# A change to a kernel

A Trainium2 kernel in Tile for eight cores. Each change is traced through the code before it is run; then its result is given, and at the end why.

## The inputs

From the reference program:

~~~python
kernel_name = 'mk_perceiver_d1_seqx_r8_67f90d'
~~~

The reference program's inputs, by name, type and shape, before any split over the cores:

~~~text
x: bfloat16 [128, 32, 128]
ctx_1024: bfloat16 [128, 257, 128]
fside_SxS2_0: bfloat16 [32, 257]
L0_attn_Wq: bfloat16 [128, 128]
L0_attn_bq: bfloat16 [128]
L0_attn_Wk: bfloat16 [128, 128]
L0_attn_bk: bfloat16 [128]
L0_attn_Wv: bfloat16 [128, 128]
L0_attn_bv: bfloat16 [128]
L0_attn_Wo: bfloat16 [128, 128]
L0_attn_bo: bfloat16 [128]
L0_ffn_gate_w: bfloat16 [128, 8]
L0_ffn_w1: bfloat16 [8, 128, 256]
L0_ffn_b1: bfloat16 [8, 256]
L0_ffn_w2: bfloat16 [8, 256, 128]
L0_ffn_b2: bfloat16 [8, 128]
L0_ffn_ln_g: bfloat16 [8, 128]
L0_ffn_ln_b: bfloat16 [8, 128]
~~~

## The kernel

This version passes the check below. Parts that the changes do not touch are left out, as marked.

~~~python
# ... lines 1 to 4 stand in the diff
import concourse.tile as tile
from concourse import mybir
BF = mybir.dt.bfloat16
F32 = mybir.dt.float32
AF = mybir.ActivationFunctionType
ALU = mybir.AluOpType
AX = mybir.AxisListType
NB = 16
L = 32
S = 257
D = 128
H = 16
E = 8
NTB = 4
SCALE = 1.0 / float(np.sqrt(8.0))
def input_shard_spec():
    sh = ("core_a", "core_b", "hbm")
    return {"x": (sh, None, None), "ctx_1024": (sh, None, None)}
def _consts():
    p = np.arange(128)
    cols = {}
    cols["I"] = np.eye(128)
    blk8 = ((p[:, None] % 64) // 8 == np.arange(8)[None, :]).astype(np.float32)
    cols["blk8x"] = np.repeat(blk8[:, :, None], 32, axis=2).reshape(128, 256)
    blk4 = ((p[:, None] % 32) // 8 == np.arange(4)[None, :]).astype(np.float32)
    cols["blk4x"] = np.repeat(blk4[:, :, None], 32, axis=2).reshape(128, 128)
    cols["R4"] = (p[:, None] == 32 * np.arange(4)[None, :]).astype(np.float32)
    cols["ones"] = np.ones((128, 128))
    n_first = sum(v.shape[1] for v in cols.values())
    rep = np.zeros((128, 4, 4, 32))
    for b in range(4):
        for r in range(4):
            rep[32 * b + np.arange(32), b, r, np.arange(32)] = 1
    cols["Irep"] = rep.reshape(128, 512)
    n = np.arange(32)[None, :]
    m = (p % 32)[:, None]
    delta = (n - m).astype(np.float64)
    cols["decay"] = np.where(delta < 0, 0.0, np.maximum(delta, 1.0) ** -0.25)
    cols["maskV"] = (p[:, None] // 32 == (np.arange(32) // 8)[None, :]).astype(np.float32)
    cols["hsel"] = np.tile((p[:, None] // 32 == np.arange(4)[None, :]).astype(np.float32), (1, 16))
    cols["C"] = np.eye(128) - 1.0 / 128
    off, o = {}, 0
    arrs = []
    for k, v in cols.items():
        off[k] = (o, v.shape[1])
# ... lines 50 to 77 stand in the diff
            return K[0:n, o + lo:o + (w if hi is None else hi)]
        xs = cp.tile([128, NTB, D], BF, name="xs")
        V = cp.tile([128, NB, 2, D], BF, name="V")
        Vt = cp.tile([16, D], BF, name="Vt")
        Vz = cp.tile([128, NB, D], BF, name="Vz")
        fst = cp.tile([32, S], BF, name="fst")
        Wq = cp.tile([128, D], BF, name="Wq")
        Wk = cp.tile([128, D], BF, name="Wk")
        Wv = cp.tile([128, D], BF, name="Wv")
        Wo = cp.tile([128, D], BF, name="Wo")
        brow = cp.tile([128, 4, D], BF, name="brow")
        gw = cp.tile([128, E], BF, name="gw")
        w1 = cp.tile([128, E, 2 * D], BF, name="w1")
        b1 = cp.tile([128, E, 2 * D], BF, name="b1")
        w2 = cp.tile([128, E, 2, D], BF, name="w2")
        b2 = cp.tile([1, E, D], BF, name="b2")
        b2z = cp.tile([128, E, D], BF, name="b2z")
        lng = cp.tile([128, E, D], BF, name="lng")
        lnb = cp.tile([128, D], BF, name="lnb")
        wEb = cp.tile([128, NTB, 128], BF, name="wEb")
        ev.memset(Vz[:], 0.0)
        pw = cp.tile([128, E], F32, name="pw")
        eg.memset(pw[:], -0.5)
        xr = xflat.rearrange("(t p) d -> p t d", p=128)
        es_.dma_start(out=xs[:, 0], in_=xr[:, 0])
        ea.dma_start(out=K[:, 0:nfirst], in_=cdram[:, 0:nfirst])
        def load_ctx(eng, b0, b1_):
            eng.dma_start(
                out=V[:, b0:b1_, :, :],
                in_=ctx[b0:b1_, 0:256, :].rearrange("b (p c) d -> p b c d", c=2),
            )
        load_ctx(ea, 0, 2)
        load_ctx(es_, 2, 4)
        es_.dma_start(out=fst[:], in_=fs[:, :])
        es_.dma_start(out=Vt[:], in_=ctx[:, 256, :])
        es_.dma_start(out=xs[:, 1:], in_=xr[:, 1:])
        load_ctx(es_, 4, 8)
        load_ctx(es_, 8, 12)
        for j in range(4):
            es_.dma_start(out=Vz[32 * j:32 * j + 1, j:NB:4, :], in_=ctx[j:NB:4, 256, :].unsqueeze(0))
        load_ctx(es_, 12, 16)
        es_.dma_start(out=K[:, nfirst:], in_=cdram[:, nfirst:])
        es_.dma_start(out=Wq[:], in_=ins["L0_attn_Wq"][:, :])
        es_.dma_start(out=Wk[:], in_=ins["L0_attn_Wk"][:, :])
        es_.dma_start(out=Wv[:], in_=ins["L0_attn_Wv"][:, :])
        es_.dma_start(out=Wo[:], in_=ins["L0_attn_Wo"][:, :])
        es_.dma_start(out=gw[:], in_=ins["L0_ffn_gate_w"][:, :])
        es_.dma_start(out=w2[:], in_=ins["L0_ffn_w2"][:, :, :].rearrange("e (p c) d -> p e c d", c=2))
        es_.dma_start(out=b2[:], in_=ins["L0_ffn_b2"][:, :].unsqueeze(0))
        es_.dma_start(out=w1[:], in_=ins["L0_ffn_w1"][:, :, :].rearrange("e d f -> d e f"))
        es_.dma_start(out=lng[:], in_=ins["L0_ffn_ln_g"][:, :].partition_broadcast(128))
        I = k("I")
        ones = k("ones")
        scr = nc.dram_tensor("scr", [NTB, H, 128, 8], F32)
        If32 = cp.tile([128, 128], F32, name="If32")
        gwf = cp.tile([128, E], F32, name="gwf")
        x1 = cp.tile([128, NTB, D], F32, name="x1")
        x2 = cp.tile([128, NTB, D], F32, name="x2")
        xtT = cp.tile([128, NTB, D], BF, name="xtT")
        wE = cp.tile([128, NTB, E], F32, name="wE")
        wET = cp.tile([128, NTB, D], BF, name="wET")
        mT = cp.tile([128, 2, L], BF, name="mT")
        m256 = cp.tile([128, L], BF, name="m256")
        KT = cp.tile([128, NB, 2, 128], BF, name="KT")
        KTt = cp.tile([128, 16], BF, name="KTt")
        qT = cp.tile([128, NTB, 128], BF, name="qT")
        Qb = cp.tile([128, NB, 8, L], BF, name="Qb")
        w2c = cp.tile([128, E, 2, D], BF, name="w2c")
        VbX = cp.tile([128, NTB, 4, 4, 36], BF, name="VbX")
        osb = cp.tile([128, NTB, D], BF, name="osb")
        every = cp.tile([128, 8, NTB, D], BF, name="every")
        def psb(name, shape, dt_, tag):
            return pp.tile(shape, dt_, name=name, tag=tag, bufs={"s": 3, "nd": 3, "b": 2}[tag])
        def ln_stats(src, tag):
            st = wp.tile([128, 6], F32, name="st" + tag, tag="st" + tag)
            mv = wp.tile([128, 2], F32, name="mv" + tag, tag="mv" + tag)
            rs = wp.tile([128, 1], F32, name="rs" + tag, tag="rs" + tag)
            ev.bn_stats(st[:], src)
            ev.bn_aggr(mv[:], st[:])
            eg.tensor_scalar(rs[:], mv[:, 1:2], 1e-5, None, ALU.add)
            eg.tensor_tensor(rs[:], rs[:], pw[:, 0:1], ALU.pow)
# ... lines 159 to 162 left out
        def late_loads():
            for i, nme in enumerate(("bq", "bk", "bv", "bo")):
                es_.dma_start(out=brow[0:1, i, :], in_=ins["L0_attn_" + nme][:].unsqueeze(0))
            es_.dma_start(out=lnb[0:E, :], in_=ins["L0_ffn_ln_b"][:, :])
        Ets, EMts = {}, {}
        def q_stats(ts):
            n = len(ts)
            mv = wp.tile([128, 4, 2], F32, name="mvq%d" % ts[0], bufs=1)
            rs = wp.tile([128, 4], F32, name="rsq%d" % ts[0], bufs=1)
            for i, t in enumerate(ts):
                st = wp.tile([128, 6], F32, name="stq")
                ev.bn_stats(st[:], xs[:, t, :])
                ev.bn_aggr(mv[:, i, :], st[:])
            eg.tensor_scalar(rs[:, 0:n], mv[:, 0:n, 1], 1e-5, None, ALU.add)
            eg.tensor_tensor(rs[:, 0:n], rs[:, 0:n], pw[:, 0:n], ALU.pow)
            return [(t, mv[:, i, 0:1], rs[:, i:i + 1]) for i, t in enumerate(ts)]
        def q_norm(t, mean, rstd):
            xq = wp.tile([128, D], BF, name="xq", bufs=4)
            ev.tensor_scalar(xq[:], xs[:, t, :], mean, rstd, ALU.subtract, ALU.mult)
            return t, xq
        def q_build(t, xq, eng):
            pq = psb("pq", [128, 128], BF, "b")
            et.transpose(pq[:], xq[:], I)
            ev.tensor_copy(qT[:, t, :], pq[:])
            for jj in range(2):
                eng.tensor_tensor(
                    Qb[:, 4 * t + 2 * jj:4 * t + 2 * jj + 2, :, :],
                    qT[:, t, 64 * jj:64 * jj + 64].rearrange("p (b l) -> p b l", b=2).unsqueeze(2).to_broadcast([128, 2, 8, L]),
                    k("blk8x").rearrange("p (h l) -> p h l", h=8).unsqueeze(1).to_broadcast([128, 2, 8, L]),
                    ALU.mult,
                )
        def pre_k(t, j2):
            pk = psb("pk", [128, 2, 2, 128], BF, "nd")
            for jj in range(2):
                for c in range(2):
                    et.transpose(pk[:, jj, c, :], V[:, 4 * t + 2 * j2 + jj, c, :], I)
            (ea.copy if j2 == 0 else ev.tensor_copy)(KT[:, 4 * t + 2 * j2:4 * t + 2 * j2 + 2, :, :], pk[:])
        def masks():
            pm = psb("pm", [128, 2, L], BF, "b")
            for c in range(2):
                et.transpose(pm[:, c, :], fst[:, c:256:2], k("I", 0, 32, 32))
            ev.tensor_copy(mT[:], pm[:])
            pm2 = psb("pm2", [128, L], F32, "b")
            et.matmul(pm2[:], lhsT=fst[:, 256:257].to_broadcast([32, 128]), rhs=k("I", 0, 32, 32), start=True, stop=True)
            ev.tensor_copy(m256[:], pm2[:])
            pkt = psb("pkt", [128, 16], BF, "b")
            et.transpose(pkt[:], Vt[:], k("I", 0, 16, 16))
            ev.tensor_copy(KTt[:], pkt[:])
        def tail(t):
            Et = wp.tile([128, 2, 256], BF, name="Et")
            for r in range(2):
                rr = slice(64 * r, 64 * r + 64)
                pst = psb("pst", [128, 512], F32, "s")
                for j in range(4):
                    b = 4 * t + j
                    et.matmul(pst[32 * j:32 * j + 32, 0:256], lhsT=KTt[rr, b:b + 1].to_broadcast([64, 32]), rhs=Qb[rr, b, :, :],
                              start=True, stop=True, tile_position=(64 * r, 32 * j))
                ea.activation(Et[:, r, :], pst[:, 0:256], AF.Exp, scale=SCALE)
            EMt = wp.tile([128, 2, 256], BF, name="EMt")
            eg.tensor_tensor(
                EMt[:].rearrange("p r (h l) -> p (r h) l", h=8), Et[:].rearrange("p r (h l) -> p (r h) l", h=8),
                m256[:].unsqueeze(1).to_broadcast([128, H, L]), ALU.mult)
            Ets[t], EMts[t] = Et, EMt
        nmdn, nds, ExMs = {}, {}, {}
        def scores(b):
            Ex = bp.tile([128, 2, 2, 256], BF, name="Ex")
            EM = bp.tile([128, 2, 2, 256], BF, name="EM")
            pss = [psb("ps%d" % r, [128, 2, 256], F32, "s") for r in range(2)]
            for c in range(2):
                for r in range(2):
                    rr = slice(64 * r, 64 * r + 64)
                    et.matmul(pss[r][:, c, :], lhsT=KT[rr, b, c, :], rhs=Qb[rr, b, :, :], start=True, stop=True)
            for r in range(2):
                ea.activation(Ex[:, r], pss[r][:], AF.Exp, scale=SCALE)
                (eg if (b % 4 == 1 and r == 1) else ev).tensor_tensor(
                    EM[:, r].rearrange("p c (h l) -> p c h l", h=8),
                    Ex[:, r].rearrange("p c (h l) -> p c h l", h=8),
                    mT[:].unsqueeze(2).to_broadcast([128, 2, 8, L]), ALU.mult)
            ExMs[b] = (Ex, EM)
        def av(b):
            t, j = b // 4, b % 4
            jj = j % 2
            if jj == 0:
                nds[b // 2] = psb("nd", [128, 2, 2, 128], F32, "nd")
            nd = nds[b // 2]
# ... lines 248 to 253 stand in the diff
                        lh = slice(128 * (g % 2), 128 * (g % 2) + 128)
                        if s < 2:
                            rhs = (EM, Ex)[q][:, g // 2, s, lh]
                            lhsT = V[:, b, s, r] if q == 0 else ones[:, 0:32]
                        else:
                            rhs = (EMt, Et)[q][:, g // 2, lh]
                            lhsT = Vz[:, b, r] if q == 0 else k("R4", j, j + 1).to_broadcast([128, 32])
                        et.matmul(nd[r, jj, q, :], lhsT=lhsT, rhs=rhs, start=(s == 0), stop=(s == 2), tile_position=(0, 32 * g))
        def evac(t, j2):
            if j2 == 0:
                nm = wp.tile([128, 4, 4, L], BF, name="nm")
                dn = wp.tile([128, 4, 4, L], BF, name="dn")
                nmdn[t] = (nm, dn)
            nm, dn = nmdn[t]
            nd = nds.pop(2 * t + j2)
            blk = k("blk4x").rearrange("p (h l) -> p h l", h=4)
            ea.copy(
                dn[:, :, 2 * j2:2 * j2 + 2, :].rearrange("p h b l -> p b h l"),
                nd[:, :, 1, :].rearrange("p j (h l) -> p j h l", h=4))
            ev.tensor_tensor(
# ... lines 274 to 280 stand in the diff
                    for q in q_stats([1, 2, 3]):
                        qst[q[0]] = q
                elif b == 2:
                    for q in range(1, 4):
                        qst[q] = q_norm(*qst[q])
                elif b in (3, 5, 7):
                    q_build(*qst[(b - 1) // 2], eg)
                    if b == 3:
# ... lines 289 to 299 stand in the diff
                if t + 1 < NTB:
                    if j == 0:
# ... lines 302 to 312 stand in the diff
                et.matmul(po[:, 128 + h4:144:4], lhsT=dn[:, h4, :, :].rearrange("p b l -> p (b l)"), rhs=k("R4"), start=True, stop=True)
            for h4 in range(4):
                et.matmul(po[:, 0:128], lhsT=nm[:, h4, :, :].rearrange("p b l -> p (b l)"), rhs=I, start=(h4 == 0), stop=(h4 == 3))
            rd = wp.tile([128, H], F32, name="rd")
            ev.reciprocal(rd[:], po[:, 128:144])
            o1 = wp.tile([128, H, 8], F32, name="o1")
# ... lines 319 to 343 stand in the diff
                et.matmul(pqk[:, i, :], lhsT=brow[:, i, :], rhs=ones, start=False, stop=True)
            qk = wp.tile([128, 2, 128], BF, name="qk")
            ev.tensor_copy(qk[:], pqk[:])
            Kb = wp.tile([128, 4, 8, L], BF, name="Kb")
            for jh in range(2):
                (ev if jh == 0 or t == NTB - 1 else eg).tensor_tensor(
                    Kb[:, 2 * jh:2 * jh + 2],
                    qk[:, 1, 64 * jh:64 * jh + 64].rearrange("p (b l) -> p b l", b=2).unsqueeze(2).to_broadcast([128, 2, 8, L]),
                    k("blk8x").rearrange("p (h l) -> p h l", h=8).unsqueeze(1).to_broadcast([128, 2, 8, L]),
                    ALU.mult)
            pv = psb("pv", [128, 4, 128], F32, "b")
            for j in range(4):
                et.matmul(pv[:, j, :], lhsT=xnT[:, j, :, :].rearrange("p r l -> p (r l)"), rhs=Wv[:], start=True, stop=False)
                et.matmul(pv[:, j, :], lhsT=ones, rhs=brow[:, 2, :], start=False, stop=True)
# ... lines 358 to 364 stand in the diff
            for g2 in range(2):
                for j in range(4):
                    for r in range(2):
# ... lines 368 to 381 stand in the diff
                    et.matmul(pnd[32 * j:32 * j + 32, g, :], lhsT=ED[:, g, j, :], rhs=VbX[:, t, j, g, :], start=True, stop=True, tile_position=(0, 32 * j))
            rdb = wp.tile([128, 4, 4], F32, name="rdb")
            ev.reciprocal(rdb[:], pnd[:, :, 32:36])
            o2 = wp.tile([128, 4, 4, 8], BF, name="o2")
# ... lines 386 to 412 stand in the diff
            ev.tensor_copy(sc[:], pg[:])
            mx = wp.tile([128, 8], F32, name="mx")
            ev.max(mx[:], sc[:])
            dl = wp.tile([128, 1], F32, name="dl")
            ev.tensor_tensor(dl[:], mx[:, 0:1], mx[:, 1:2], ALU.subtract)
            th = wp.tile([128, 1], F32, name="th")
            ea.activation(th[:], dl[:], AF.Tanh, scale=0.5)
            a_ = wp.tile([128, 1], F32, name="a_")
            ev.tensor_scalar(a_[:], th[:], -0.5, 0.5, ALU.mult, ALU.add)
            m1 = wp.tile([128, E], F32, name="m1")
            ev.tensor_scalar(m1[:], sc[:], mx[:, 0:1], th[:], ALU.is_ge, ALU.mult)
            m2 = wp.tile([128, E], F32, name="m2")
# ... lines 425 to 436 stand in the diff
                for ee in range(2):
                    e = 2 * e2 + ee
                    for c in range(2):
# ... lines 440 to 446 stand in the diff
                pz = psb("pz", [128, 4, D], F32, "nd")
                et.matmul(pz[:], lhsT=xtT[:, t, :], rhs=k("C").unsqueeze(1).to_broadcast([128, 4, 128]), start=True, stop=False)
                et.matmul(pz[:], lhsT=ones, rhs=b2z[:, es, :], start=False, stop=False)
                for e4 in range(4):
                    e = 4 * hf + e4
                    for c in range(2):
                        et.matmul(pz[:, e4, :], lhsT=hT[:, e, c, :], rhs=w2c[:, e, c, :], start=False, stop=(e4 == 3 and c == 1))
                sq = wp.tile([128, 4, D], BF, name="sq")
# ... lines 455 to 498 stand in the diff
                inc = cc.remote_dma_broadcast_einops(every[:, :, t0:t1], osb[:, t0:t1, :], remote_sem=recv, repeat="R p t d -> S p R t d")
# ... lines 500 to 544 stand in the diff
~~~

## The check

Each version is built for the chip and then run in the instruction-level simulator with its race detector on. The run must end, and the outputs must be finite and agree with the reference within bounds. A version can fail by a data race, a semaphore race, a deadlock, NaN or inf, wrong values, a read of memory that it has not written, or a refusal by the build. The simulator fills memory that was never written with NaN and refuses most reads of bytes that still belong to an earlier tile. Tile gives a tile its slot at its first write; tiles of one tag take their slots in the order in which the code first writes them, while other ready work may be reordered; a deadlock over slots is found when the kernel is built.

## Change 1, to the kernel above

~~~diff
--- before.py
+++ after.py
@@ -1,4 +1,3 @@
-import heapq
 import numpy as np
 import ml_dtypes
 import concourse.bass as bass
@@ -50,28 +49,268 @@
         o += v.shape[1]
         arrs.append(v.astype(np.float32))
     return np.concatenate(arrs, axis=1).astype(ml_dtypes.bfloat16), off, n_first
-class Pin:
-    def __init__(self, tc, eng, name, on):
-        self.tc, self.eng, self.name, self.on = tc, eng, name, on
+SLOT_LAT = {"vector": 0.14, "scalar": 0.2, "gpsimd": 0.08, "tensor": 0.2}
+TB_BIAS = 6.0
+class Recorder:
+    def __init__(self, tc):
+        self.tc, self.ops, self.tiles, self.tb, self.cut = tc, [], {}, 0, True
+    def split(self):
+        self.cut = True
+    def add(self, eng, calls, dur, lat, reads, writes, kind=None):
+        self.ops.append(dict(eng=eng, calls=calls, dur=dur, lat=lat, reads=reads, writes=writes, tb=self.tb, kind=kind, pin=True))
+    def barrier_op(self, eng, fn, reads):
+        self.split()
+        self.add(eng, [fn], 0.3, 3.0, [region(r) for r in reads], [], "send")
+    def record(self, name, eng, attr, args, kw):
+        aps = [(i, v) for i, v in list(enumerate(args)) + list(kw.items()) if hasattr(v, "ap") and hasattr(v, "tensor")]
+        outs = [v for i, v in aps if i in ("out", 0) or i == "accum_out"]
+        ins = [v for i, v in aps if not (i in ("out", 0) or i == "accum_out")]
+        f = getattr(eng, attr)
+        call = lambda: f(*args, **kw)
+        reads, writes = [region(v) for v in ins], [region(v) for v in outs]
+        if name == "tensor" and attr == "matmul" and not kw.get("start", True):
+            reads = reads + writes
+        dur, lat = cost(name, attr, args, kw, outs, ins)
+        kind = None
+        if name == "scalar" and attr == "activation":
+            fn = str(args[2])
+            kind = "exp" if "Exp" in fn else "gelu" if "Gelu" in fn else None
+        if name == "tensor" and not self.cut and self.ops and self.ops[-1]["eng"] == "tensor":
+            o = self.ops[-1]
+            o["calls"].append(call)
+            o["dur"] += dur
+            o["reads"] += reads
+            o["writes"] += writes
+        else:
+            self.add(name, [call], dur + (0.1 if name == "tensor" else 0.0), lat, reads, writes, kind)
+        self.cut = False
+    def schedule(self):
+        ops = self.ops
+        n = len(ops)
+        preds = [set() for _ in range(n)]
+        hist = {}
+        touch = {}
+        last_exp, last_dma = [], {}
+        for i, o in enumerate(ops):
+            for regs, wr in ((o["reads"], False), (o["writes"], True)):
+                for r in regs:
+                    for (j, r2, w2) in hist.get(r[0], ()):
+                        if j != i and (wr or w2) and overlap(r, r2):
+                            preds[i].add(j)
+            for regs, wr in ((o["reads"], False), (o["writes"], True)):
+                for r in regs:
+                    hist.setdefault(r[0], []).append((i, r, wr))
+                    touch.setdefault(r[0], set()).add(i)
+            if o["kind"] == "exp":
+                last_exp.append(i)
+        exp_src = {r[0] for i in last_exp for r in ops[i]["reads"]}
+        feeds = [i for i, o in enumerate(ops) if o["eng"] == "tensor" and any(r[0] in exp_src for r in o["writes"])]
+        gelu_src = {r[0] for o in ops if o["kind"] == "gelu" for r in o["reads"]}
+        for i, o in enumerate(ops):
+            if o["kind"] == "gelu":
+                preds[i].update(last_exp)
+            if o["eng"] == "tensor" and any(r[0] in gelu_src for r in o["writes"]):
+                preds[i].update(feeds)
+            if o["kind"] == "load":
+                if o["eng"] in last_dma:
+                    preds[i].add(last_dma[o["eng"]])
+                last_dma[o["eng"]] = i
+        succ = [[] for _ in range(n)]
+        for i in range(n):
+            for j in preds[i]:
+                succ[j].append(i)
+        def edge(j, i):
+            if ops[j]["kind"] == "load" and ops[i]["kind"] == "load" and ops[j]["eng"] == ops[i]["eng"]:
+                return 0.0
+            if ops[j]["kind"] == "exp" and ops[i]["kind"] == "gelu":
+                return 0.0
+            if ops[j]["eng"] == ops[i]["eng"] and ops[j]["eng"] in ("tensor",):
+                return 0.0
+            return ops[j]["lat"]
+        bl = [0.0] * n
+        for i in range(n - 1, -1, -1):
+            bl[i] = ops[i]["dur"] + max([edge(i, k) + bl[k] for k in succ[i]] or [0.0])
+        prio = [bl[i] + TB_BIAS * (NTB - 1 - ops[i]["tb"]) for i in range(n)]
+        npred = [len(p) for p in preds]
+        ready = [0.0] * n
+        cand = {}
+        for i in range(n):
+            if npred[i] == 0:
+                cand.setdefault(ops[i]["eng"], set()).add(i)
+        first, remaining, cap, held = {}, {}, {}, {}
+        for name, idx in touch.items():
+            if name in self.tiles:
+                tag, bufs = self.tiles[name]
+                cap[tag] = bufs
+                held.setdefault(tag, [0.0] * bufs)
+                remaining[name] = len(idx)
+        alloc, endt = set(), {}
+        free, order, dma_free = {}, [], 0.0
+        table = None
+        done = 0
+        while done < n:
+            best = None
+            for e, cs in cand.items():
+                fe = free.get(e, 0.0)
+                eb = None
+                for i in cs:
+                    t = max(fe, ready[i])
+                    ok = True
+                    need = {}
+                    for r in ops[i]["writes"]:
+                        if r[0] in self.tiles and r[0] not in alloc:
+                            need.setdefault(self.tiles[r[0]][0], set()).add(r[0])
+                    for tag, names in need.items():
+                        h = sorted(held[tag])
+                        if len(h) < len(names):
+                            ok = False
+                            break
+                        t = max(t, h[len(names) - 1])
+                    if not ok:
+                        continue
+                    key = (t if t > fe + 1e-9 else fe, -prio[i], i)
+                    if eb is None or key < eb[0]:
+                        eb = (key, t, i, need)
+                if eb and (best is None or eb[0] < best[0]):
+                    best = eb + (e,)
+            assert best is not None, "no instruction can be issued"
+            _, t, i, need, e = best
+            o = ops[i]
+            cand[e].discard(i)
+            for tag, names in need.items():
+                for nm in names:
+                    held[tag].remove(min(held[tag]))
+                    alloc.add(nm)
+            dur = o["dur"]
+            if o["kind"] in ("exp", "gelu") and table != o["kind"]:
+                dur += 1.3 if table else 0.0
+                table = o["kind"]
+            end = t + dur
+            free[e] = end
+            fin = end + o["lat"]
+            if o["kind"] in ("load", "dma"):
+                dma_free = max(dma_free, end + 0.2) + o["xfer"]
+                fin = dma_free + o["lat"]
+            o["t"] = t
+            order.append(i)
+            for nm in {r[0] for r in o["reads"] + o["writes"]}:
+                if nm in remaining:
+                    remaining[nm] -= 1
+                    endt[nm] = max(endt.get(nm, 0.0), fin)
+                    if remaining[nm] == 0:
+                        held[self.tiles[nm][0]].append(endt[nm])
+            for k in succ[i]:
+                lt = edge(i, k)
+                ready[k] = max(ready[k], (fin if lt == o["lat"] else end + lt))
+                npred[k] -= 1
+                if npred[k] == 0:
+                    cand.setdefault(ops[k]["eng"], set()).add(k)
+            done += 1
+        self.span = max(free.values())
+        for i in order:
+            for c in ops[i]["calls"]:
+                r = c()
+                if ops[i]["kind"] != "send":
+                    self.tc.keep_in_program_order(r)
+def region(ap):
+    name = ap.tensor.name
+    pairs = ap.ap
+    if "DRAM" in str(ap.space).upper():
+        span = sum(abs(st) * (c - 1) for st, c in pairs)
+        return (name, 0, 1, ap.offset, ap.offset + span + 1)
+    F = 1
+    for d in ap.tensor.shape[1:]:
+        F *= d
+    span = sum(abs(st) * (c - 1) for st, c in pairs[1:])
+    step = max(1, pairs[0][0] // F)
+    p0, f0 = ap.offset // F, ap.offset % F
+    return (name, p0, p0 + step * (pairs[0][1] - 1) + 1, f0, f0 + span + 1)
+def overlap(a, b):
+    return a[1] < b[2] and b[1] < a[2] and a[3] < b[4] and b[3] < a[4]
+def free_elems(ap):
+    n = 1
+    for _, c in ap.ap[1:]:
+        n *= c
+    return n
+def is_psum(ap):
+    return "PSUM" in str(ap.space).upper()
+def cost(name, attr, args, kw, outs, ins):
+    if attr == "dma_start":
+        return 0.45, 0.9
+    n = max(free_elems(v) for v in outs + ins) if outs + ins else 1
+    wide = any(str(v.dtype).endswith("32") for v in outs + ins)
+    ps = any(is_psum(v) for v in outs + ins)
+    lat = SLOT_LAT[name]
+    if name == "vector":
+        if attr == "reciprocal":
+            return (8 * n + 60) / 960, lat
+        if attr in ("tensor_reduce", "bn_stats"):
+            return (n + 60) / 960, lat
+        if attr == "memset":
+            return n / 1900 + 0.01, lat
+        return ((n + 120) if ps else (n + 60) if wide else (n / 2 + 58)) / 960, lat
+    if name == "scalar":
+        return (n + 61) / 1200, lat
+    if name == "gpsimd":
+        if "pow" in str(args):
+            return 0.35 + 0.158 * n, lat
+        if attr == "memset":
+            return n / 1150, lat
+        if attr == "tensor_copy":
+            return n / 1000 + 0.1, lat
+        return 2.1e-3 * n + 0.1 if attr == "tensor_tensor" else 0.18, lat
+    nn = free_elems(outs[0])
+    lhsT = kw.get("lhsT", ins[0] if ins else None)
+    kk, mm = lhsT.ap[0][1], free_elems(lhsT)
+    par = (4 if kk <= 32 else 2 if kk <= 64 else 1) * (4 if mm <= 32 else 2 if mm <= 64 else 1)
+    if par >= 8 and "tile_position" not in kw:
+        par = 1
+    if "tile_position" not in kw and mm <= 64:
+        par = 1
+    f = 4 if str(lhsT.dtype).endswith("float32") else 1
+    return max(0.012, nn * 0.65e-3 * f / par), lat
+class Rec:
+    def __init__(self, R, eng, name):
+        self.R, self.eng, self.name = R, eng, name
     def __getattr__(self, attr):
-        f = getattr(self.eng, attr)
-        def g(*a, **k):
-            r = f(*a, **k)
-            return self.tc.keep_in_program_order(r) if self.name in self.on else r
-        return g
+        if attr == "dma_start":
+            def dma(out, in_):
+                R = self.R
+                kind = "load" if "DRAM" in str(in_.space).upper() and "scr" not in in_.tensor.name else "dma"
+                R.split()
+                R.add(self.name, [lambda: self.eng.dma_start(out=out, in_=in_)], 0.45, 0.9, [region(in_)], [region(out)], kind)
+                nb = 1
+                for _, c in out.ap:
+                    nb *= c
+                R.ops[-1]["xfer"] = nb * 2 / 180e3 if kind == "load" else 0.9
+                R.split()
+            return dma
+        return lambda *a, **k: self.R.record(self.name, self.eng, attr, a, k)
+class RecPool:
+    def __init__(self, R, pool, name, bufs):
+        self.R, self.pool, self.name, self.bufs = R, pool, name, bufs
+    def tile(self, shape, dt_, name, tag=None, bufs=None):
+        kw = {}
+        if tag is not None:
+            kw["tag"] = tag
+        if bufs is not None:
+            kw["bufs"] = bufs
+        t = self.pool.tile(shape, dt_, name=name, **kw)
+        self.R.tiles[t[:].tensor.name] = ((self.name, tag or name), bufs or self.bufs)
+        return t
 def kernel(tc, ins, outs):
     nc = tc.nc
-    everything = ("vector", "scalar", "gpsimd", "tensor", "sync")
-    on = set(everything)
-    ev, ea, eg, et, es_ = (Pin(tc, getattr(nc, n), n, on) for n in ("vector", "scalar", "gpsimd", "tensor", "sync"))
+    R = Recorder(tc)
+    ev, ea, eg, et, es_ = (Rec(R, getattr(nc, n), n) for n in ("vector", "scalar", "gpsimd", "tensor", "sync"))
     x, ctx, fs = ins["x"], ins["ctx_1024"], ins["fside_SxS2_0"]
     out = outs[0]
     carr, coff, nfirst = _consts()
     cdram = nc.inline_tensor(carr, name="consts")
     xflat = x[:, :, :].flatten_outer_dims()
     oflat = out[:, :, :].flatten_outer_dims()
-    with tc.sbuf_pool(name="const", bufs=1) as cp, tc.sbuf_pool(name="work", bufs=3) as wp, \
-            tc.sbuf_pool(name="big", bufs=4) as bp, tc.psum_pool(name="ps", bufs=1) as pp:
+    with tc.sbuf_pool(name="const", bufs=1) as cp, tc.sbuf_pool(name="work", bufs=3) as wp_, \
+            tc.sbuf_pool(name="big", bufs=4) as bp_, tc.psum_pool(name="ps", bufs=1) as pp_:
+        wp, bp, pp = (RecPool(R, p, n, b) for p, n, b in ((wp_, "work", 3), (bp_, "big", 4), (pp_, "ps", 1)))
         K = cp.tile([128, carr.shape[1]], BF, name="K")
         def k(name, lo=0, hi=None, n=128):
             o, w = coff[name]
@@ -248,6 +487,7 @@
             Ex, EM = ExMs.pop(b)
             Et, EMt = Ets[t], EMts[t]
             for q in (1, 0):
+                R.split()
                 for s in range(3):
                     for g in range(4):
                         r = slice(32 * g, 32 * g + 32)
@@ -274,7 +514,7 @@
                 nm[:, :, 2 * j2:2 * j2 + 2, :].rearrange("p h b l -> p b h l"),
                 nd[:, :, 0, :].rearrange("p j (h l) -> p j h l", h=4),
                 blk.unsqueeze(1).to_broadcast([128, 2, 4, L]), ALU.mult)
-        def gen_A():
+        def do_A():
             for b in range(NB + 1):
                 t, j = b // 4, b % 4
                 if b == 1:
@@ -289,11 +529,14 @@
                         ev.memset(b1[:], 0.0)
                         ev.memset(b2z[:], 0.0)
                         es_.dma_start(out=b1[0:1, :, :], in_=ins["L0_ffn_b1"][:, :].unsqueeze(0))
+                R.tb = min(t, NTB - 1)
                 if b < NB:
                     scores(b)
                     if j == 0:
                         tail(t)
+                R.split()
                 if b > 0:
+                    R.tb = (b - 1) // 4
                     av(b - 1)
                     if j % 2 == 0:
                         evac((b - 1) // 4, ((b - 1) % 4) // 2)
@@ -302,11 +545,7 @@
                         pass
                     elif j >= 2:
                         pre_k(t + 1, j - 2)
-                if j == 1 and t > 0:
-                    spawn(0.0, gen_post(t - 1))
-                yield 1.35
-            spawn(0.0, gen_post(NTB - 1))
-        def gen_post(t):
+        def do_post(t):
             nm, dn = nmdn[t]
             po = psb("po", [128, 144], F32, "nd")
             for h4 in range(4):
@@ -319,25 +558,20 @@
             ev.tensor_tensor(
                 o1[:], po[:, 0:128].rearrange("p (h e) -> p h e", h=H),
                 rd[:].unsqueeze(2).to_broadcast([128, H, 8]), ALU.mult)
-            yield 1.0
             osc = wp.tile([128, D], F32, name="osc")
             es_.dma_start(out=scr[t].rearrange("h p e -> p h e"), in_=o1[:])
             for y0 in range(2):
                 es_.dma_start(
                     out=osc[y0:128:2, :],
                     in_=scr[t].rearrange("h (j y l) e -> y j h (l e)", j=4, y=2)[y0])
-            yield 5.6
             eg.tensor_tensor(x1[:, t, :], osc[:], xs[:, t, :], ALU.add)
-            spawn(0.4, gen_B(t))
-        def gen_B(t):
+        def do_B(t):
             xn = wp.tile([128, D], BF, name="xn")
             layernorm(x1[:, t, :], xn[:], "b")
-            yield 2.2
             pT = psb("pT", [128, 512], F32, "b")
             et.matmul(pT[:], lhsT=xn[:], rhs=k("Irep"), start=True, stop=True)
             xnT = wp.tile([128, 4, 4, L], BF, name="xnT")
             ea.copy(xnT[:].rearrange("p b r l -> p (b r l)"), pT[:])
-            yield 1.1
             pqk = psb("pqk", [128, 2, 128], F32, "b")
             for i, w in ((1, Wk), (0, Wq)):
                 et.matmul(pqk[:, i, :], lhsT=w[:], rhs=xnT[:, :, 0, :], start=True, stop=False)
@@ -358,7 +592,6 @@
             ev.tensor_tensor(
                 VbX[:, t].rearrange("p j g c -> p (j g) c")[:, :, 0:32], pv[:].rearrange("p j (g c) -> p (j g) c", g=4),
                 k("maskV").unsqueeze(1).to_broadcast([128, 16, 32]), ALU.mult)
-            yield 2.3
             ED = wp.tile([128, 4, 4, L], BF, name="ED")
             Eb = wp.tile([128, 2, 256], BF, name="Eb")
             psq = [psb("pS%d" % r, [128, 512], F32, "s") for r in range(2)]
@@ -368,14 +601,11 @@
                         rr = slice(64 * r, 64 * r + 64)
                         o_ = 128 * g2 + 32 * j
                         et.matmul(psq[r][:, o_:o_ + 32], lhsT=Kb[rr, j, 4 * g2:4 * g2 + 4, :].rearrange("p h l -> p (h l)"), rhs=qk[rr, 0, 32 * j:32 * j + 32], start=True, stop=True)
-            if t == NTB - 1:
-                exps_done()
             for r in range(2):
                 ea.activation(Eb[:, r, :], psq[r][:, 0:256], AF.Exp, scale=SCALE)
             ev.tensor_tensor(
                 ED[:].rearrange("p g b l -> p (g b) l"), Eb[:].rearrange("p r (x l) -> p (r x) l", l=L),
                 k("decay").unsqueeze(1).to_broadcast([128, 16, L]), ALU.mult)
-            yield 1.7
             pnd = psb("pnd", [128, 4, 36], F32, "b")
             for g in range(4):
                 for j in range(4):
@@ -386,27 +616,21 @@
             ev.tensor_tensor(
                 o2[:], pnd[:, :, 0:32].rearrange("p g (k e) -> p g k e", k=4),
                 rdb[:].unsqueeze(3).to_broadcast([128, 4, 4, 8]), ALU.mult)
-            yield 1.2
             po2 = psb("po2", [128, 128], BF, "b")
             et.transpose(po2[:], o2[:].rearrange("p g k e -> p (g k e)"), I)
             o2T = wp.tile([128, 128], BF, name="o2T")
             ea.copy(o2T[:], po2[:])
-            yield 0.6
             px = psb("px", [128, 128], F32, "b")
             et.matmul(px[:], lhsT=ones, rhs=brow[:, 3, :], start=True, stop=False)
             et.matmul(px[:], lhsT=o2T[:], rhs=Wo[:], start=False, stop=True)
             ev.tensor_tensor(x2[:, t, :], px[:], x1[:, t, :], ALU.add)
-            yield 1.6
             xt = wp.tile([128, D], F32, name="xt")
             layernorm(x2[:, t, :], xt[:], "c")
-            yield 2.0
             pT3 = psb("pT3", [128, 128], F32, "b")
             et.transpose(pT3[:], xt[:], If32[:])
             xtf = wp.tile([128, 128], F32, name="xtf")
             ev.tensor_copy(xtf[:], pT3[:])
             ea.copy(xtT[:, t, :], pT3[:])
-            spawn(0.0, gen_C(t), c_gate)
-            yield 0.8
             pg = psb("pg", [128, E], F32, "b")
             et.matmul(pg[:], lhsT=xtf[:], rhs=gwf[:], start=True, stop=True)
             sc = wp.tile([128, E], F32, name="sc")
@@ -425,12 +649,10 @@
             ev.tensor_scalar(m2[:], sc[:], mx[:, 1:2], a_[:], ALU.is_ge, ALU.mult)
             ev.tensor_tensor(wE[:, t, :], m1[:], m2[:], ALU.add)
             ev.tensor_copy(wEb[:, t, 0:E], wE[:, t, :])
-            yield 1.8
             pw8 = psb("pw8", [128, 128], BF, "b")
             et.transpose(pw8[:], wEb[:, t, :], I)
             ev.tensor_copy(wET[:, t, :], pw8[:])
-            yield 0
-        def gen_C(t):
+        def do_C(t):
             hT = wp.tile([128, E, 2, 128], BF, name="hT", bufs=4)
             for e2 in range(4):
                 ph = psb("ph", [128, 2, 2, 128], F32, "s")
@@ -440,7 +662,6 @@
                         et.matmul(ph[:, ee, c, :], lhsT=w1[:, e, c:256:2], rhs=xtT[:, t, :], start=True, stop=False)
                         et.matmul(ph[:, ee, c, :], lhsT=b1[:, e, c:256:2], rhs=ones, start=False, stop=True)
                 ea.activation(hT[:, 2 * e2:2 * e2 + 2], ph[:], AF.Gelu)
-                yield 0.6
             zg = wp.tile([128, E, D], BF, name="zg")
             for hf in range(2):
                 es = slice(4 * hf, 4 * hf + 4)
@@ -455,44 +676,35 @@
                 ea.activation(sq[:], pz[:], AF.Square)
                 ss = wp.tile([128, 4], F32, name="ss")
                 ev.tensor_reduce(ss[:], sq[:], AX.X, ALU.add)
-                yield 1.6
                 rz = wp.tile([128, 4], F32, name="rz")
                 eg.tensor_scalar(rz[:], ss[:], 1.0 / D, 1e-6, ALU.mult, ALU.add)
                 eg.tensor_tensor(rz[:], rz[:], pw[:, 0:4], ALU.pow)
                 eg.tensor_tensor(rz[:], rz[:], wE[:, t, es], ALU.mult)
-                yield 1.7
                 zc = wp.tile([128, 4, D], BF, name="zc")
                 ev.tensor_tensor(zc[:], pz[:], rz[:].unsqueeze(2).to_broadcast([128, 4, D]), ALU.mult)
                 ev.tensor_tensor(zg[:, es, :], zc[:], lng[:, es, :], ALU.mult)
-                yield 0.3
-            yield 1.2
             pf = psb("pf", [128, D], F32, "b")
             et.matmul(pf[:], lhsT=wET[:, t, :], rhs=lnb[:], start=True, stop=False)
             for e in range(E):
                 et.matmul(pf[:], lhsT=I, rhs=zg[:, e, :], start=False, stop=(e == E - 1))
             ev.tensor_tensor(osb[:, t, :], pf[:], x2[:, t, :], ALU.add)
-            c_done(t)
-            yield 0
         def weights_prep():
             eg.tensor_copy(gwf[:], gw[:])
             eg.tensor_copy(If32[:], I)
             eg.tensor_copy(VbX[:].rearrange("p t j g c -> p (t j g) c")[:, :, 32:36],
                            k("hsel", 0, 4).unsqueeze(1).to_broadcast([128, NTB * 16, 4]))
-            yield 6.0
             w2s = wp.tile([128, 16], F32, name="w2s", bufs=1)
             for e in range(E):
                 ev.tensor_reduce(w2s[:, 2 * e:2 * e + 2], w2[:, e], AX.X, ALU.add)
                 eg.tensor_scalar(w2s[:, 2 * e:2 * e + 2], w2s[:, 2 * e:2 * e + 2], 1.0 / D, None, ALU.mult)
                 eg.tensor_tensor(
                     w2c[:, e], w2[:, e], w2s[:, 2 * e:2 * e + 2].unsqueeze(2).to_broadcast([128, 2, D]), ALU.subtract)
-                yield 1.5
             b2s = wp.tile([1, E], F32, name="b2s", bufs=1)
             for h in range(2):
                 hs = slice(4 * h, 4 * h + 4)
                 ev.tensor_reduce(b2s[:, hs], b2[:, hs], AX.X, ALU.add)
                 eg.tensor_scalar(b2s[:, hs], b2s[:, hs], 1.0 / D, None, ALU.mult)
                 eg.tensor_tensor(b2z[0:1, hs], b2[:, hs], b2s[:, hs].unsqueeze(2).to_broadcast([1, 4, D]), ALU.subtract)
-                yield 1.5
         def send(t0, t1):
             with tc.collective(replica_groups=[list(range(8))], shared_outs=[every[:, :, t0:t1]], sems=1) as cc:
                 (recv,) = cc.sems
@@ -500,45 +712,29 @@
                 cc.wait_inc(recv, inc, acquire=[every[:, :, t0:t1]])
             ofr = oflat.rearrange("(r t p) d -> t p r d", r=8, t=NTB)
             for t in range(t0, t1):
-                (es_ if t % 2 else ea).dma_start(out=ofr[t], in_=every[:, :, t])
-        queue, seq, now, gates = [], [0], [0.0], {"exps": None}
-        c_gate = "exps"
-        def spawn(dt, g, gate=None):
-            t0 = now[0] + dt
-            if gate is not None:
-                if gates[gate] is None:
-                    held.append(g)
-                    return
-                t0 = max(t0, gates[gate])
-                gates[gate] = t0 + 3.2
-            seq[0] += 1
-            heapq.heappush(queue, (t0, seq[0], g))
-        held = []
-        def exps_done():
-            gates["exps"] = now[0] + 0.8
-            for g in held:
-                spawn(0.0, g, "exps")
-        done = set()
-        def c_done(t):
-            done.add(t)
-            if done == {0, 1, 2}:
-                send(0, 3)
-            elif len(done) == NTB:
-                send(3, 4)
-        qst = {}
-        for q in q_stats([0]):
-            q_build(*q_norm(*q), ev)
+                (nc.sync if t % 2 else nc.scalar).dma_start(out=ofr[t], in_=every[:, :, t])
+        R.tb = 0
+        do_q0 = q_stats([0])
+        q_build(*q_norm(*do_q0[0]), ev)
         pre_k(0, 0)
         pre_k(0, 1)
         masks()
         for mt in (brow, lnb, wEb):
             eg.memset(mt[:], 0.0)
         late_loads()
-        now[0] = 5.0
-        spawn(0.0, gen_A())
-        spawn(12.0, weights_prep())
-        while queue:
-            now[0], _, g = heapq.heappop(queue)
-            dt = next(g, None)
-            if dt is not None:
-                spawn(dt, g)
+        qst = {}
+        do_A()
+        R.tb = NTB - 1
+        weights_prep()
+        for t in range(NTB):
+            R.tb = t
+            do_post(t)
+            do_B(t)
+        for t in range(NTB):
+            R.tb = t
+            do_C(t)
+            if t == 2:
+                R.barrier_op("gpsimd", lambda: send(0, 3), [osb[:, 0:3]])
+            elif t == 3:
+                R.barrier_op("gpsimd", lambda: send(3, 4), [osb[:, 3:4]])
+        R.schedule()
~~~

### Trace

1. Hunks in order.
- Import: `heapq` goes.
- `Pin` becomes `Recorder`, `region`, `overlap`, `cost`, `Rec` and `RecPool`. Pools work, big and ps are wrapped; const is not.
- `av`: an `R.split()` per q, which touches PSUM tag "nd".
- `gen_A` becomes `do_A`: `R.tb` and one more split, spawns gone.
- `gen_post`, `gen_B`, `gen_C` and `weights_prep` lose their yields, spawns, `exps_done` and `c_done`.
- `send`: output DMAs go through raw `nc.sync` and `nc.scalar`.
- Driver: everything is recorded, then `R.schedule()` emits it.

2. Are leftovers dangling? The visible uses of `spawn`, `exps_done`, `c_gate`, `c_done` and `queue` all sit in minus lines, as do those of the old driver's `held`. The yields in A, post, B, C and weights_prep are also minus lines. `qst = {}` precedes `do_A()`, whose closure reads it. `q_stats([0])` returns one triple and `q_build(*q_norm(*do_q0[0]), ev)` unpacks it. Lines 159 to 162 are left out; they define `layernorm`. Closes.

3. Wrapper signatures. `RecPool.tile(shape, dt_, name, tag, bufs)` matches `psb`'s call and `bufs=1`, `bufs=4`. `dma(out, in_)` matches the keyword calls. Each visible activation passes its function as `args[2]`. Pointer scalars (`mean`, `rstd`, `th[:]`) are positional APs with index above 0, so they are reads. The DMA op gets `xfer`, which the load and dma branches read; "send" never enters that branch.

4. Can the reordering lose a dependency? `preds` compares every earlier region of the same tensor when one side writes. `region` takes an envelope: partitions p0 to p0+step*(n-1)+1, free f0 to f0+span+1.
- `osc[y0:128:2,:]` at y0=0: partitions 0 to 127, step 2, an envelope wider than the bytes.
- `VbX[..., 32:36]`: offset 32, a span covering nearly all of VbX, overlapping the mask write at columns 0:32. Conservative.
- `scr[t]`: the write span covers 16*128*8 elements from t*16384; the two reads fall inside, so write before read.
- `brow`: memset, then DMA into `[0:1, i, :]`; partition 0 overlaps, ordered.

Strides are positive and zero strides give span 0, so no access is understated. Tile tracks dependencies again on the emitted order.

5. Are matmul groups torn? A tensor call joins the previous op only if the last op is tensor and no split occurred; ops on other engines intervene as their own entry. Thus a merged op is consecutive calls, and its `calls` are emitted together.
- `av`: the split is before s=0, so one op holds 12 matmuls, s=0,1,2 for g=0..3 of one `[jj, q]`.
- Does q=0's `start` break q=1? The Trainium skill's PSUM page says `first_mm` clears the bits of the whole bank on the written quadrants, not the data. The q ops write disjoint columns and may swap, but each group is finished inside its op. The cleared bits belong to a finished group.
- `pqk`: i=1 runs both matmuls, then i=0; consecutive calls, one op.
- `pz`: the C matmul, the b2z matmul and 8 w2c matmuls follow the last gelu with no split; one op. `pf` and `po` likewise.

No group crosses ops.

6. Merges across logical steps. At j=1 `av` of j=0 has no evac and no pre_k, so at j=2 of t=1 the next `scores` matmuls join av's q=0 op: it needs two "s" slots, with 3 there. At j=3, `pre_k` joins av's q=0 op: one more "nd" slot beside that of nd itself, again within 3. Does any merge create a cycle? Predecessors always have smaller indices: every exp is recorded in do_A or do_B, before do_C, so the exp-to-gelu and feeds-to-ph edges also point backward. The graph is acyclic.

7. Slots. `schedule` takes a slot only from `held[tag]`, refilled when `remaining[nm] == 0`, that is, after all accessors of an earlier tile are in `order`. The emitted order therefore never writes a fourth tile of a 3-slot tag before an old one's last use was emitted. With slots given at first write, Tile needs only earlier instructions. A build cycle does not follow from this order.

8. Can the greedy choice itself stick at `assert best is not None`? Tested where slots hold each other:
- nm and dn have 3 slots for t=0..3. The evacs of t=3 wait for a `po` op. The two t=3 nd tiles hold 2 of 3 "nd" slots; the third serves po(0). po drains into rd and o1, and o1 frees through its DMA.
- "b" has 2: a blocked pT(3), waiting for xnT, holds one; pqk and pv of earlier t use the other. pv drains into const VbX, never blocked.
- "s": both psq tiles or both score tiles are taken by one op, so no half-acquired pair; pst takes one and drains into Et, whose 3 slots free with av.
- pz comes after hT, after gelu, after every exp, so it cannot crowd out attention.
- Ex/EM have 4: b frees at av(b). A bad interleaving would need scores of later pairs far ahead of earlier ones; `TB_BIAS` of 6 per t and the backward path favour earlier t.

Full times cannot be run by hand; no hold-and-wait cycle is found, though this is not proved.

9. First writes. Vz, pw, brow, lnb, wEb, b1 and b2z memsets are recorded before their partial DMAs or reads, and overlap forces that order. `every` is filled by the collective and read under `acquire`.

10. `send`. `barrier_op` reads `osb[:, 0:3]`, so it follows the three osb writes; the second follows t=3. Does it need `every` recorded? Only `send` touches `every` and `out`, and those instructions are traced by Tile at emission. Each call has its own `recv` and a disjoint slice. Could gpsimd's wait trap peers? The broadcast precedes the wait in the same call, and the schedule is the same on all eight cores, so each peer sends before it waits. The output DMAs are now unpinned; their data dependence is through the acquire on `every`.

11. Operand legality: the replayed calls keep their engines and operands, so gpsimd gains no PSUM operand. The pool sizes printed are 3, 4 and 1 as earlier, with `psb` supplying the same bufs; no space growth.

12. Weighing. The riskiest new access is the reordered first write into rotating tags, closed by `held[...]` being refilled only when `remaining` reaches 0. Next is the bank-clearing `start` in "nd", closed by each group being one op. The residue is the greedy assertion and builder behaviour around APs recorded before their slot exists. No certain fault is found; the forecast is a pass.

Verdict before the run: it passes the check (chance of passing: 75 in 100).

### Result

The version passed the check.

## Why change 1 passed

A near version read memory that it had not written, or went out of bounds:

~~~text
concourse.bass_interp.WorkerFailure: Worker process crashed during simulation: 1 (exit code 1), 2 (exit code 1), 3 (exit code 1), 4 (exit code 1), 5 (exit code 1), 6 (exit code 1), 7 (exit code 1), 8 (exit code 1)
Worker 1 raised RuntimeError: Attempt to read data for sbuf tensor VbX_141 (id: 41) accessed memory that's partially uninitialized
(The other workers' errors are in this exception's `raised`, and on stderr.)
~~~

From that version to this one:

~~~diff
--- before.py
+++ after.py
@@ -725,9 +725,10 @@
         qst = {}
         do_A()
+        R.tb = NTB - 1
+        weights_prep()
         for t in range(NTB):
             R.tb = t
             do_post(t)
             do_B(t)
-        weights_prep()
         for t in range(NTB):
             R.tb = t
~~~

`Recorder.schedule` builds its edges from the order in which calls are recorded. In the loop over `ops`, op `i` is compared only with entries already in `hist`, so the overlap edges in `preds[i]` can come only from earlier ops. A write recorded after its reader therefore becomes the successor of that read, a WAR edge, and never its source.

`VbX` is filled by two writers. `do_B` writes columns 0:32 with the `maskV` multiply. `weights_prep` writes columns 32:36 from `hsel`. The `pnd` matmul in `do_B` reads all 36 through `rhs=VbX[:, t, j, g, :]`.

In the near version `weights_prep()` stands after the post/B loop, so the `hsel` copy is recorded after every `pnd` matmul and is held behind them. The first of those reads finds columns 32:36 never written, and the simulator reports `VbX_141` as "partially uninitialized". `gwf` and `If32`, also written in `weights_prep` and read in `do_B`, have the same inverted order; that run stopped at `VbX` first.

Here `weights_prep()` precedes the loop, so all three writes are recorded before their readers and the overlap test orders them. The deciding rule, that a read is ordered only behind writes recorded earlier, comes from the code; the message confirms it.

On a chip. No chip run of this version is shown, and a pass in the simulator leaves that open.

The trace in hindsight. The forecast was right, but its reasons do not include what decides the case. Step 9 lists first writes for "Vz, pw, brow, lnb, wEb, b1 and b2z" and omits `VbX`, `gwf`, `If32`, `w2c`, four of the tiles that `weights_prep` writes. Step 4 names the two `VbX` writers and closes on region envelopes, without asking whether the `hsel` copy is recorded before the `pnd` read. Step 6's join stands: at j=1 of t=1 `av` is followed by neither evac nor `pre_k`, so the next recorded call is `scores` at j=2, and it joins that op. False words in step 10: "gpsimd's wait". The `cc.wait_inc` in `send` only declares the count that the semaphore will gain and itself holds no engine; this core's later accesses of the acquired slice of `every` wait for it. Step 10's conclusion stands. The pass settles step 8's open greedy assertion and the build's slots for this order.

To carry over. When a kernel is recorded first and its dependencies are derived from recording order, check for each tile filled by a separate preparation routine that the routine is called before the first recorded reader, including tiles with two writers of different columns.
